# Gated cross-attention and quantized gated feed-forward block over sixteen batches

A Trainium2 kernel in raw Bass, and a series of changes to it. Each change is traced through the code, then its result is given.

For each of sixteen batches the kernel normalises `x`, computes scores of eight heads against the context, takes their row maxima, recomputes the scores transposed and shifted, and exponentiates and sums them with a column of ones. The tensor queue runs this as a software pipeline over eight PSUM banks: `bank_table` assigns a bank to each score, shifted score, transpose and weighted sum, and `bank_free` waits for the consumer of that bank's previous holder. The vector engine takes maxima and builds shifted queries, the scalar engine does the exponentials and PSUM copies, and Pool builds keys, queries and rounded weights. Sums go through DRAM on the sync queue to form reciprocals, after which the residual is normalised again and put through a gated feed-forward part in four chunks. Explicit semaphores order all engines.

## The inputs

The reference program's inputs, by name, type and shape:

~~~text
x: float32 [16, 128, 256]
ctx_2048: float32 [16, 128, 256]
g_xattn: float32 [1]
g_ffn: float32 [1]
L0_xattn_gamma: float32 []
L0_ffn_gate_w: float32 [256, 768]
L0_ffn_up_w: float32 [256, 768]
L0_ffn_down_w: float32 [768, 256]
L0_ffn_gate_scale: float32 [768]
L0_ffn_up_scale: float32 [768]
L0_ffn_down_scale: float32 [256]
~~~

## The kernel

This version passes the check below.

~~~python
import concourse.bass as bass
from concourse import mybir
from contextlib import ExitStack
NB = 16
D = 128
L = 256
NH = 8
DH = D // NH
P = 128
LT = L // P
NG = 4
PAR = 2
FILLS = LT * NG
LEAD = 15
ASIDE = 1
RING = 8
STEP = "stssttttssPTststst"
SLOTW = 32
CH = 4
NCH = NB // CH
TOK = CH * P
I = 768
IT = I // P
HT = L // P
WD = 2
EPS = 1e-5
E4M3_MIN_EXP = 2.0 ** -6
E4M3_MAGIC = 1.5 * 2.0 ** 20
HALF = HT * I // 2
HALF_BINADES = (1, 2, 4, 5, 6, 8)
HALF_ROUNDED = (2, 3, 5, 6, 7, 8)
def bank_table():
    total = NB * FILLS
    order = [("s", n) for n in range(LEAD - 3)] + [("T", 0)] + [("s", n) for n in range(LEAD - 3, LEAD)]
    for b in range(NB):
        at = {"s": FILLS * b + LEAD, "t": FILLS * b, "T": b + 1, "P": b - 1}
        for kind in STEP:
            if 0 <= at[kind] < (total if kind in "st" else NB):
                order.append((kind, at[kind]))
            at[kind] += 1
    order.append(("P", NB - 1))
    last_plain = order.index(("s", total - 1))
    table, held = {}, {}
    for at, (kind, n) in enumerate(order):
        bank = at % RING
        if at > last_plain:
            bank = 2 + at % (RING - 2)
        if kind == "t" and n >= total - FILLS:
            bank = 3 + n % 3
        if kind == "P" and n >= NB - 2:
            bank = 7
        table[kind, n] = bank, held.get(bank)
        held[bank] = kind, n
    return table, held
def build(nc, x, ctx, g_xattn, g_ffn, gamma, gate_w, up_w, down_w, gate_scale, up_scale, down_scale, out):
    f32, f32r, bf16, f16, u32 = (mybir.dt.float32, mybir.dt.float32r, mybir.dt.bfloat16,
                                 mybir.dt.float16, mybir.dt.uint32)
    ALU = mybir.AluOpType
    ACT = mybir.ActivationFunctionType
    AX = mybir.AxisListType
    es = ExitStack()
    with es:
        def sb(name, shape, dt=f32):
            return es.enter_context(nc.sbuf_tensor(name, shape, dt))
        def sem(name):
            return es.enter_context(nc.semaphore(name))
        def sems(name, n):
            return [sem(f"{name}{j}") for j in range(n)]
        u_scr = nc.dram_tensor("u_scr", (NB, NH, SLOTW, L), f32, kind="Internal").ap()
        r_scr = nc.dram_tensor("r_scr", (NB, NH, L), f32, kind="Internal").ap()
        ident = sb("ident", [P, P])
        mask = sb("mask", [P, PAR])
        one = sb("one", [P, PAR])
        mhalf = sb("mhalf", [P, CH])
        x_sb = sb("x_sb", [P, NB, L])
        c_sb = sb("c_sb", [P, NB, L])
        km = sb("km", [P, 4, PAR, L])
        qn = sb("qn", [P, 3, L])
        qm = sb("qm", [P, 2, PAR, L])
        nm = sb("nm", [P, 2, LT, P])
        p_t = sb("p_t", [P, 2, FILLS, PAR * L])
        v_t = sb("v_t", [P, 3, LT, NH, SLOTW])
        u_sb = sb("u_sb", [P, 2, PAR, L])
        u_n = sb("u_n", [P, 2, CH, L])
        r_n = sb("r_n", [P, 2, CH, L])
        s_sp = sb("s_sp", [P, 2, CH * NH * L // P])
        r_sp = sb("r_sp", [P, 2, CH * NH * L // P])
        r_inv = sb("r_inv", [P, 2, CH * NH * L // P])
        stats = sb("stats", [P, NB, 6])
        mv = sb("mv", [P, NB, 2])
        neg_m = sb("neg_m", [P, NB])
        veps = sb("veps", [P, NB])
        rstd = sb("rstd", [P, NB])
        stats2 = sb("stats2", [P, NB, 6])
        mv2 = sb("mv2", [P, NB, 2])
        veps2 = sb("veps2", [P, NB])
        rstd2 = sb("rstd2", [P, NB])
        neg_m2 = sb("neg_m2", [P, NB])
        shift2 = sb("shift2", [P, NB])
        xn2 = sb("xn2", [P, CH, L])
        gates = sb("gates", [P, 3])
        tanhs = sb("tanhs", [P, 2])
        c_att = sb("c_att", [P, 1])
        gs = sb("gs", [P, IT])
        us = sb("us", [P, IT])
        gs_half = sb("gs_half", [P, IT])
        gus = sb("gus", [P, IT])
        ds_row = sb("ds_row", [P, L])
        w_all = sb("w_all", [P, 3, HT * I])
        w_exp = sb("w_exp", [P, 3, HT * I])
        w_gu = sb("w_gu", [P, 2, HT * I], f16)
        wg, wu = (w_gu[:, m].rearrange("p (t n) -> p t n", t=HT) for m in range(2))
        wd = sb("wd", [P, IT, L], f32r)
        f_hi = sb("f_hi", [P, IT, TOK], f32r)
        f_lo = sb("f_lo", [P, IT, TOK], f32r)
        x_t = w_exp[:].rearrange("p m n -> p (m n)")[:, 0:NCH * HT * TOK].bitcast(f16).rearrange(
            "p (c a t n) -> p c a t n", c=NCH, a=2, t=HT)
        th, ga, fu = (sb(name, [P, 2, TOK]) for name in ("th", "ga", "fu"))
        yo, o_sb = (p_t[:, 1, CH * m:CH * (m + 1), :].rearrange("p (s a) n -> p s (a n)", s=2) for m in range(2))
        ps = es.enter_context(nc.psum_tensor("ps", [P, 8, 512], f32))
        PS_T, PS_Y = 4, 6
        PS_T0 = 0
        bank_of, last_use = bank_table()
        def gate_bank(n, m):
            return (2, 6)[m] if n == 0 else (0 if n % 2 else 2) + m
        GROUPS = ((0, 1), (1, 4), (4, 8), (8, 12), (12, 16))
        def group_of(b):
            return [n for n, (lo, hi) in enumerate(GROUPS) if lo <= b < hi][0]
        x_in = sems("x_in", len(GROUPS))
        c_in = sems("c_in", len(GROUPS))
        gates_in = sem("gates_in")
        scales_in = sem("scales_in")
        w_in = sems("w_in", 3)
        consts = sem("consts")
        masks_ok = sem("masks_ok")
        nm_ok = sem("nm_ok")
        tanh_ok = sem("tanh_ok")
        coef_ok = sem("coef_ok")
        st1_ok = sem("st1_ok")
        ag1_ok = sem("ag1_ok")
        v1_ok = sem("v1_ok")
        r1_ok = sem("r1_ok")
        qn_ok = sem("qn_ok")
        qm_ok = sem("qm_ok")
        k_ok = sem("k_ok")
        s_ok = sems("s_ok", NG)
        max_ok = sem("max_ok")
        m_ok = sem("m_ok")
        vt_sb = sem("vt_sb")
        st_ok = sems("st_ok", NG)
        exp_ok = sem("exp_ok")
        pv_ok = sem("pv_ok")
        u_ok = sem("u_ok")
        u_out = sems("u_out", 4)
        sum_in = sems("sum_in", 2)
        inv_ok = sem("inv_ok")
        rec_ok = sem("rec_ok")
        rec_out = sems("rec_out", 2)
        un_in = sems("un_in", 2)
        rn_in = sems("rn_in", 2)
        att_ok = sem("att_ok")
        x1_ok = sem("x1_ok")
        w_exp_ok = sem("w_exp_ok")
        w_mag = sem("w_mag")
        w_sum = sem("w_sum")
        w_ok = sem("w_ok")
        st2_ok = sem("st2_ok")
        ag2_ok = sem("ag2_ok")
        v2_ok = sem("v2_ok")
        r2_ok = sem("r2_ok")
        sh2_ok = sem("sh2_ok")
        n2_ok = sem("n2_ok")
        t_ok = sem("t_ok")
        hi_ok = sem("hi_ok")
        lo_ok = sem("lo_ok")
        gu_ok = sem("gu_ok")
        th_ok = sem("th_ok")
        ga_ok = sem("ga_ok")
        fu_ok = sem("fu_ok")
        fh_ok = sem("fh_ok")
        fl_ok = sem("fl_ok")
        fl_last = sem("fl_last")
        y_ok = sem("y_ok")
        yo_ok = sem("yo_ok")
        o_ok = sem("o_ok")
        last_ok = sem("last_ok")
        out_ok = sem("out_ok")
        block = es.enter_context(nc.Block())
        @block.sync
        def _(sp):
            def load(src, dst, done, n):
                lo, hi = GROUPS[n]
                sp.dma_start(dst[:, lo:hi, :], src[lo:hi].rearrange("b p l -> p b l")).then_inc(done[n], 16)
            for n in range(2):
                load(x, x_sb, x_in, n)
                load(ctx, c_sb, c_in, n)
            for j, src in enumerate((g_xattn, g_ffn, gamma)):
                sp.dma_start(gates[:, j:j + 1], src.rearrange("(a c) -> a c", c=1).broadcast_to([P, 1])
                             ).then_inc(gates_in, 16)
            for n in range(2, len(GROUPS)):
                load(x, x_sb, x_in, n)
                load(ctx, c_sb, c_in, n)
            for m, w in enumerate((gate_w, up_w, down_w)):
                src = w.rearrange("(t p) n -> p t n", p=P)
                sp.dma_start(w_all[:, m].rearrange("p (t n) -> p t n", t=src.shape[1]), src).then_inc(w_in[m], 16)
            for dst, src in ((gs, gate_scale), (us, up_scale)):
                sp.dma_start(dst[:], src.rearrange("(t p) -> p t", p=P),
                             allow_slow_non_contiguous=True).then_inc(scales_in, 16)
            sp.dma_start(ds_row[:], down_scale.rearrange("(a c) -> a c", a=1).broadcast_to([P, L])
                         ).then_inc(scales_in, 16)
            def save_u(b):
                sp.wait_ge(u_ok, b + 1)
                for e in range(PAR):
                    dst = u_scr[b].rearrange("(g e) r q -> g e r q", e=PAR)[:, e]
                    sp.dma_start(dst, u_sb[:, b % 2, e, :]
                                 ).then_inc(u_out[b % 4], 16)
            def load_sums(c):
                for b in range(CH * c, CH * (c + 1)):
                    sp.wait_ge(u_out[b % 4], 32 * (b // 4 + 1))
                if c >= 2:
                    sp.wait_ge(inv_ok, c - 1)
                sp.dma_start(s_sp[:, c % 2, :], u_scr[CH * c:CH * (c + 1), :, 0, :].rearrange("b h q -> (b h) q")
                             ).then_inc(sum_in[c % 2], 16)
            def load_heads(c):
                if c >= 2:
                    sp.wait_ge(x1_ok, c - 1)
                for j in range(CH):
                    sp.dma_start(u_n[:, c % 2, j, :], u_scr[CH * c + j, :, 1:1 + DH, :]).then_inc(un_in[c % 2], 16)
            def save_reciprocals(c):
                sp.wait_ge(rec_ok, c + 1)
                sp.dma_start(r_scr[CH * c:CH * (c + 1)].rearrange("b h q -> (b h) q"), r_sp[:, c % 2, :]
                             ).then_inc(rec_out[c % 2], 16)
            def load_reciprocals(c):
                sp.wait_ge(rec_out[c % 2], 16 * (c // 2 + 1))
                for j in range(CH):
                    src = r_scr[CH * c + j].rearrange("h (a q) -> h a q", a=1).broadcast_to([NH, DH, L])
                    sp.dma_start(r_n[:, c % 2, j, :], src).then_inc(rn_in[c % 2], 16)
            for b in range(NB):
                save_u(b)
                c, k = divmod(b, CH)
                if k == 3:
                    load_sums(c)
                    load_heads(c)
                if k == 1 and c > 0:
                    save_reciprocals(c - 1)
                    load_reciprocals(c - 1)
            save_reciprocals(NCH - 1)
            load_reciprocals(NCH - 1)
            def store(c):
                if c < NCH - 2:
                    sp.wait_ge(o_ok, c + 1)
                for q in range(CH):
                    if c >= NCH - 2:
                        sp.wait_ge(last_ok, 1 if c < NCH - 1 else 2 + q // 2)
                    sp.dma_start(out[CH * c + q], o_sb[:, c % 2, L * q:L * (q + 1)]).then_inc(out_ok, 16)
            for c in range(NCH):
                store(c)
            sp.wait_ge(out_ok, 16 * NB)
        @block.gpsimd
        def _(pool):
            nc.gpsimd.memset(ident[:], 0.0).then_inc(consts, 1)
            pool.wait_ge(consts, 1)
            nc.gpsimd.affine_select(out=ident[:], in_=ident[:], compare_op=ALU.not_equal, fill=1.0, base=0,
                                    pattern=[[-1, P]], channel_multiplier=1).then_inc(consts, 1)
            nc.gpsimd.memset(mhalf[:], -0.5).then_inc(consts, 1)
            pool.wait_ge(consts, 3)
            def pow_group(n):
                lo, hi = GROUPS[n]
                pool.wait_ge(ag1_ok, hi)
                nc.gpsimd.tensor_scalar(neg_m[:, lo:hi], mv[:, lo:hi, 0], -1.0, None, ALU.mult)
                nc.gpsimd.tensor_scalar(veps[:, lo:hi], mv[:, lo:hi, 1], EPS, None, ALU.add).then_inc(v1_ok, 1)
                pool.wait_ge(v1_ok, n + 1)
                nc.gpsimd.tensor_tensor(rstd[:, lo:hi], veps[:, lo:hi], mhalf[:, 0:hi - lo], ALU.pow).then_inc(r1_ok, 1)
            def keys(b):
                pool.wait_ge(masks_ok, 3)
                pool.wait_ge(c_in[group_of(b)], 16)
                if b >= 4:
                    pool.wait_ge(exp_ok, FILLS * (b - 3))
                for s in range(PAR):
                    nc.gpsimd.tensor_scalar(km[:, b % 4, s, :], c_sb[:, b, :], mask[:, 1 - s:2 - s], one[:, s:s + 1],
                                            ALU.mult, ALU.add).then_inc(k_ok, 1)
            def queries(b):
                pool.wait_ge(r1_ok, group_of(b) + 1)
                if b >= 3:
                    pool.wait_ge(qm_ok, PAR * (b - 2))
                nc.gpsimd.tensor_scalar(qn[:, b % 3, :], x_sb[:, b, :], neg_m[:, b:b + 1], rstd[:, b:b + 1],
                                        ALU.add, ALU.mult).then_inc(qn_ok, 1)
            keys(0)
            pow_group(0)
            queries(0)
            keys(1)
            pow_group(1)
            queries(1)
            nc.gpsimd.memset(v_t[:].rearrange("p s t h c -> p (s t h c)"), 0.0).then_inc(consts, 1)
            pool.wait_ge(consts, 4)
            nc.gpsimd.memset(v_t[:].rearrange("p s t h c -> p (s t h) c")[:, :, 0:1], 1.0).then_inc(consts, 1)
            def rounded(k):
                m, part = k // 2, slice(HALF * (k % 2), HALF * (k % 2 + 1))
                raw, exp = w_all[:, m, part], w_exp[:, m, part]
                to = wd[:].rearrange("p t n -> p (t n)")[:, part] if m == WD else w_gu[:, m, part]
                pool.wait_ge(w_exp_ok, k + 1)
                nc.gpsimd.tensor_scalar(exp, exp, E4M3_MIN_EXP, E4M3_MAGIC, ALU.max, ALU.mult).then_inc(w_mag, 1)
                pool.wait_ge(w_mag, k + 1)
                nc.gpsimd.tensor_tensor(raw, raw, exp, ALU.add).then_inc(w_sum, 1)
                pool.wait_ge(w_sum, k + 1)
                nc.gpsimd.tensor_tensor(to, raw, exp, ALU.subtract).then_inc(w_ok, 1)
            def attention(c):
                pool.wait_ge(un_in[c % 2], 16 * CH * (c // 2 + 1))
                pool.wait_ge(rn_in[c % 2], 16 * CH * (c // 2 + 1))
                u, r = (a[:, c % 2].rearrange("p h l -> p (h l)") for a in (u_n, r_n))
                nc.gpsimd.tensor_tensor(u, u, r, ALU.mult).then_inc(att_ok, 1)
                pool.wait_ge(att_ok, c + 1)
                x1 = x_sb[:, CH * c:CH * (c + 1), :].rearrange("p h l -> p (h l)")
                nc.gpsimd.tensor_tensor(x1, u, x1, ALU.add).then_inc(x1_ok, 1)
            def rstd_chunk(c):
                pool.wait_ge(ag2_ok, CH * (c + 1))
                at = slice(CH * c, CH * (c + 1))
                nc.gpsimd.tensor_scalar(neg_m2[:, at], mv2[:, at, 0], -1.0, None, ALU.mult)
                nc.gpsimd.tensor_scalar(veps2[:, at], mv2[:, at, 1], EPS, None, ALU.add).then_inc(v2_ok, 1)
                pool.wait_ge(v2_ok, c + 1)
                nc.gpsimd.tensor_tensor(rstd2[:, at], veps2[:, at], mhalf[:], ALU.pow).then_inc(r2_ok, 1)
                pool.wait_ge(r2_ok, c + 1)
                nc.gpsimd.tensor_tensor(shift2[:, at], neg_m2[:, at], rstd2[:, at], ALU.mult).then_inc(sh2_ok, 1)
            def norm_apply_first():
                for t in range(CH):
                    q = t
                    nc.gpsimd.tensor_scalar(xn2[:, q, :], x_sb[:, t, :], neg_m2[:, t:t + 1], rstd2[:, t:t + 1],
                                            ALU.add, ALU.mult).then_inc(n2_ok, 1)
            for b in range(NB):
                if b + 2 < NB:
                    if b + 2 in (2, 4, 8, 12) and group_of(b + 2) > 1:
                        pow_group(group_of(b + 2))
                    keys(b + 2)
                    queries(b + 2)
                if b in HALF_ROUNDED:
                    rounded(HALF_ROUNDED.index(b))
                if b == 9:
                    attention(0)
                if b == 12:
                    rstd_chunk(0)
                    norm_apply_first()
                if b == 13:
                    attention(1)
            rstd_chunk(1)
            attention(2)
            def result(c):
                pool.wait_ge(yo_ok, c + 1)
                x1 = x_sb[:, CH * c:CH * (c + 1), :].rearrange("p h l -> p (h l)")
                nc.gpsimd.tensor_tensor(o_sb[:, c % 2, :], yo[:, c % 2, :], x1, ALU.add).then_inc(o_ok, 1)
            for c in range(NCH):
                for it in range(IT):
                    if c == NCH - 1 and it == IT - 1:
                        break
                    n = IT * c + it
                    pool.wait_ge(fh_ok, n + 1)
                    nc.gpsimd.tensor_tensor(f_lo[:, it, :], fu[:, it % 2, :], f_hi[:, it, :].bitcast(f32),
                                            ALU.subtract).then_inc(fl_ok, 1)
                    if c == 0 and it == 4:
                        rstd_chunk(2)
                    if c == 1 and it == 2:
                        attention(3)
                    if c == 2 and it == 0:
                        rstd_chunk(3)
                    if it == 4 and 0 < c < NCH - 1:
                        result(c - 1)
        @block.scalar
        def _(act):
            act.wait_ge(gates_in, 48)
            nc.scalar.activation(tanhs[:], gates[:, 0:2], ACT.Tanh).then_inc(tanh_ok, 1)
            def v_out(b):
                act.wait_ge(consts, 5)
                act.wait_ge(qm_ok, PAR * (b + 1))
                if b >= 3:
                    act.wait_ge(pv_ok, b - 2)
                src = ps[:, bank_of["T", b][0], L:2 * L].rearrange("p (t h d) -> p t h d", t=LT, h=NH)
                nc.scalar.copy(v_t[:, b % 3, :, :, 1:1 + DH], src).then_inc(vt_sb, 1)
            def exps(b, i):
                n = FILLS * b + i
                act.wait_ge(st_ok[(n + ASIDE) % NG], n // NG + 1)
                if b >= 2 and i == 0:
                    act.wait_ge(pv_ok, b - 1)
                nc.scalar.activation(p_t[:, b % 2, i, :], ps[:, bank_of["t", n][0], :], ACT.Exp,
                                     scale=DH ** -0.5).then_inc(exp_ok, 1)
            def u_save(b):
                act.wait_ge(pv_ok, b + 1)
                if b >= 2:
                    act.wait_ge(u_out[(b - 2) % 4], 32 * ((b - 2) // 4 + 1))
                nc.scalar.copy(u_sb[:, b % 2].rearrange("p e q -> p (e q)"), ps[:, bank_of["P", b][0], :]).then_inc(u_ok, 1)
            def gate_tanh(n, it):
                act.wait_ge(gu_ok, n + 1)
                if n >= 2:
                    act.wait_ge(ga_ok, n - 1)
                nc.scalar.activation(th[:, it % 2, :], ps[:, gate_bank(n, 0), :], ACT.Tanh,
                                     scale=gs_half[:, it:it + 1]).then_inc(th_ok, 1)
            def fused_high(n, it):
                act.wait_ge(fu_ok, n + 1)
                nc.scalar.copy(f_hi[:, it, :], fu[:, it % 2, :]).then_inc(fh_ok, 1)
            def chunk_high(c):
                act.wait_ge(t_ok, c + 1)
                nc.scalar.copy(x_t[:, c, 0], ps[:, PS_T:PS_T + HT, :]).then_inc(hi_ok, 1)
            def norm_apply(c):
                act.wait_ge(sh2_ok, c + 1)
                act.wait_ge(t_ok, c)
                for q in range(CH):
                    t = CH * c + q
                    nc.scalar.activation(xn2[:, q, :], x_sb[:, t, :], ACT.Identity, bias=shift2[:, t:t + 1],
                                         scale=rstd2[:, t:t + 1]).then_inc(n2_ok, 1)
            v_out(0)
            for b in range(NB):
                for i in range(FILLS):
                    exps(b, i)
                    if i == 4 and b > 0:
                        u_save(b - 1)
                    if i == 4 and b + 1 < NB:
                        v_out(b + 1)
                    if i == 5 and b + 1 == NB:
                        act.wait_ge(coef_ok, 2)
                        gate_tanh(0, 0)
            for c in range(NCH):
                for it in range(IT):
                    n = IT * c + it
                    if n > 0:
                        gate_tanh(n, it)
                        fused_high(n - 1, (it - 1) % IT)
                    if n == 1:
                        u_save(NB - 1)
                    if it == 2 and c + 1 < NCH:
                        norm_apply(c + 1)
                    if it == 4 and c + 1 < NCH:
                        chunk_high(c + 1)
            fused_high(IT * NCH - 1, IT - 1)
        @block.vector
        def _(v):
            def stats_group(n):
                lo, hi = GROUPS[n]
                v.wait_ge(x_in[n], 16)
                for b in range(lo, hi):
                    nc.vector.bn_stats(stats[:, b, :], x_sb[:, b, :]).then_inc(st1_ok, 1)
                for b in range(lo, hi):
                    v.wait_ge(st1_ok, b + 1)
                    nc.vector.bn_aggr(mv[:, b, :], stats[:, b, :]).then_inc(ag1_ok, 1)
            def reduce_max(b, i):
                n = FILLS * b + i
                t, g = divmod(i, NG)
                v.wait_ge(s_ok[g], n // NG + 1)
                if b >= 2:
                    v.wait_ge(m_ok, b - 1)
                to = nm[:, b % 2, t, :].rearrange("p (g s r) -> p g s r", g=NG, s=PAR)
                nc.vector.tensor_reduce(to[:, g, :, 0],
                                        ps[:, bank_of["s", n][0], :].rearrange("p (e l) -> p e l", e=PAR),
                                        axis=AX.X, op=ALU.max, negate=True).then_inc(max_ok, 1)
            def shifted_queries(b):
                v.wait_ge(m_ok, b + 1)
                v.wait_ge(qn_ok, b + 1)
                if b >= 2:
                    v.wait_ge(exp_ok, FILLS * (b - 1))
                for e in range(PAR):
                    nc.vector.scalar_tensor_tensor(qm[:, b % 2, e, :], ps[:, bank_of["T", b][0], 0:L],
                                                   mask[:, 1 - e:2 - e], qn[:, b % 3, :],
                                                   ALU.mult, ALU.add).then_inc(qm_ok, 1)
            def binades(k):
                m, part = k // 2, slice(HALF * (k % 2), HALF * (k % 2 + 1))
                raw, exp = w_all[:, m, part], w_exp[:, m, part]
                v.wait_ge(w_in[m], 16)
                nc.vector.tensor_scalar(exp.bitcast(u32), raw.bitcast(u32), 0x7F800000, None,
                                        ALU.bitwise_and).then_inc(w_exp_ok, 1)
            def reciprocals(c):
                v.wait_ge(sum_in[c % 2], 16 * (c // 2 + 1))
                nc.vector.reciprocal(r_inv[:, c % 2, :], s_sp[:, c % 2, :]).then_inc(inv_ok, 1)
                v.wait_ge(inv_ok, c + 1)
                if c >= 2:
                    v.wait_ge(rec_out[c % 2], 16 * (c // 2))
                nc.vector.tensor_scalar(r_sp[:, c % 2, :], r_inv[:, c % 2, :], c_att[:, 0:1], None,
                                        ALU.mult).then_inc(rec_ok, 1)
            def norm_chunk(c):
                v.wait_ge(x1_ok, c + 1)
                tiles = range(CH * c, CH * (c + 1))
                for t in tiles:
                    nc.vector.bn_stats(stats2[:, t, :], x_sb[:, t, :]).then_inc(st2_ok, 1)
                for t in tiles:
                    v.wait_ge(st2_ok, t + 1)
                    nc.vector.bn_aggr(mv2[:, t, :], stats2[:, t, :]).then_inc(ag2_ok, 1)
            def chunk_low(c, bank=PS_T):
                v.wait_ge(hi_ok, c + 1)
                nc.vector.tensor_tensor(x_t[:, c, 1], ps[:, bank:bank + HT, :], x_t[:, c, 0],
                                        ALU.subtract).then_inc(lo_ok, 1)
            nc.vector.memset(nm[:].rearrange("p s t c -> p (s t c)"), 0.0).then_inc(nm_ok, 1)
            v.wait_ge(consts, 2)
            nc.vector.tensor_reduce(mask[:], ident[:].rearrange("p (g e d) -> p e g d", g=NG, e=PAR),
                                    axis=AX.XY, op=ALU.add).then_inc(masks_ok, 1)
            firsts = ident[:].rearrange("p (g s r) -> p g s r", g=NG, s=PAR)
            for s in range(PAR):
                nc.vector.tensor_reduce(one[:, s:s + 1], firsts[:, :, s, 0:1], axis=AX.XY,
                                        op=ALU.add).then_inc(masks_ok, 1)
            stats_group(0)
            stats_group(1)
            def between(b):
                if b == 0:
                    v.wait_ge(tanh_ok, 1)
                    nc.vector.tensor_tensor(c_att[:], tanhs[:, 0:1], gates[:, 2:3], ALU.mult).then_inc(coef_ok, 1)
                if b in (0, 3, 7):
                    stats_group({0: 2, 3: 3, 7: 4}[b])
                if b in HALF_BINADES:
                    binades(HALF_BINADES.index(b))
                if b in (7, 11, 15):
                    v.wait_ge(coef_ok, 1)
                    reciprocals((b - 7) // CH)
                if b == 9:
                    v.wait_ge(scales_in, 48)
                    nc.vector.tensor_scalar(ds_row[:], ds_row[:], tanhs[:, 1:2], None, ALU.mult)
                    nc.vector.tensor_scalar(gs_half[:], gs[:], 0.5, None, ALU.mult).then_inc(coef_ok, 1)
                    v.wait_ge(coef_ok, 2)
                    nc.vector.tensor_tensor(gus[:], gs_half[:], us[:], ALU.mult).then_inc(coef_ok, 1)
                if b == 12:
                    norm_chunk(0)
            v.wait_ge(nm_ok, 1)
            for b in range(NB):
                for i in range(FILLS):
                    reduce_max(b, i)
                    if i == 3 and b > 0:
                        between(b - 1)
                        shifted_queries(b - 1)
            shifted_queries(NB - 1)
            between(NB - 1)
            v.wait_ge(t_ok, 1)
            nc.vector.tensor_copy(x_t[:, 0, 0], ps[:, PS_T0:PS_T0 + HT, :]).then_inc(hi_ok, 1)
            chunk_low(0, PS_T0)
            norm_chunk(1)
            v.wait_ge(coef_ok, 3)
            def scale_out(c):
                v.wait_ge(y_ok, c + 1)
                if c >= 2:
                    v.wait_ge(o_ok, c - 1)
                scale = ds_row[:].rearrange("p (a b l) -> p a b l", a=1, b=1).broadcast_to([P, 2, 2, L])
                nc.vector.tensor_tensor(yo[:, c % 2, :].rearrange("p (a b l) -> p a b l", a=2, b=2),
                                        ps[:, PS_Y:PS_Y + 2, :].rearrange("p a (b l) -> p a b l", b=2),
                                        scale, ALU.mult).then_inc(yo_ok, 1)
            for c in range(NCH):
                for it in range(IT):
                    n = IT * c + it
                    v.wait_ge(th_ok, n + 1)
                    nc.vector.scalar_tensor_tensor(ga[:, it % 2, :], th[:, it % 2, :], 1.0,
                                                   ps[:, gate_bank(n, 0), :], ALU.add, ALU.mult).then_inc(ga_ok, 1)
                    v.wait_ge(ga_ok, n + 1)
                    if n >= 2:
                        v.wait_ge(fl_ok, n - 1)
                    nc.vector.scalar_tensor_tensor(fu[:, it % 2, :], ps[:, gate_bank(n, 1), :],
                                                   gus[:, it:it + 1], ga[:, it % 2, :],
                                                   ALU.mult, ALU.mult).then_inc(fu_ok, 1)
                    if c == 0 and it == 4:
                        reciprocals(3)
                    if c > 0 and it == 1:
                        scale_out(c - 1)
                    if c == NCH - 1 and it == 3:
                        v.wait_ge(yo_ok, c)
                        v.wait_ge(out_ok, 16 * CH * (c - 1))
                        x1 = x_sb[:, CH * (c - 1):CH * c, :].rearrange("p h l -> p (h l)")
                        nc.vector.tensor_tensor(o_sb[:, (c - 1) % 2, :], yo[:, (c - 1) % 2, :], x1,
                                                ALU.add).then_inc(last_ok, 1)
                    if it == 4 and c + 1 < NCH:
                        chunk_low(c + 1)
                    if (c, it) in ((0, 3), (1, 5)):
                        norm_chunk(c + 2)
            v.wait_ge(fh_ok, IT * NCH)
            nc.vector.tensor_tensor(f_lo[:, IT - 1, :], fu[:, (IT - 1) % 2, :], f_hi[:, IT - 1, :].bitcast(f32),
                                    ALU.subtract).then_inc(fl_last, 1)
            v.wait_ge(o_ok, NCH - 2)
            last = (NCH - 1) % 2
            for n in range(2):
                half = slice(2 * L * n, 2 * L * (n + 1))
                y, o = yo[:, last, half], o_sb[:, last, half]
                v.wait_ge(y_ok, NCH + n)
                nc.vector.tensor_tensor(y.rearrange("p (b l) -> p b l", b=2),
                                        ps[:, PS_Y + n, :].rearrange("p (b l) -> p b l", b=2),
                                        ds_row[:].rearrange("p (b l) -> p b l", b=1).broadcast_to([P, 2, L]),
                                        ALU.mult).then_inc(yo_ok, 1)
                v.wait_ge(yo_ok, NCH + n)
                t = CH * (NCH - 1) + 2 * n
                nc.vector.tensor_tensor(o, y, x_sb[:, t:t + 2, :].rearrange("p h l -> p (h l)"),
                                        ALU.add).then_inc(last_ok, 1)
        @block.tensor
        def _(pe):
            def bank_free(held):
                if held is not None and held[0] == "s":
                    pe.wait_ge(max_ok, held[1] + 1)
                if held is not None and held[0] == "t":
                    pe.wait_ge(exp_ok, held[1] + 1)
                if held is not None and held[0] == "T":
                    pe.wait_ge(qm_ok, PAR * (held[1] + 1))
                    pe.wait_ge(vt_sb, held[1] + 1)
                if held is not None and held[0] == "P":
                    pe.wait_ge(u_ok, held[1] + 1)
            def scores(n):
                if n >= FILLS * NB:
                    return
                b, i = divmod(n, FILLS)
                t, g = divmod(i, NG)
                if i == 0:
                    pe.wait_ge(k_ok, PAR * (b + 1))
                    pe.wait_ge(qn_ok, b + 1)
                bank, held = bank_of["s", n]
                bank_free(held)
                rows = slice(SLOTW * g, SLOTW * (g + 1))
                nc.tensor.matmul(ps[:, bank, :], qn[rows, b % 3, P * t:P * (t + 1)],
                                 km[rows, b % 4].rearrange("p e l -> p (e l)"), start=True, stop=True).then_inc(s_ok[g], 1)
            def scores_t(n):
                b, i = divmod(n, FILLS)
                t, g = i // NG, (i + ASIDE) % NG
                if i == 0:
                    pe.wait_ge(qm_ok, PAR * (b + 1))
                bank, held = bank_of["t", n]
                bank_free(held)
                rows = slice(SLOTW * g, SLOTW * (g + 1))
                for e in range(PAR):
                    last = nc.tensor.matmul(ps[:, bank, L * e:L * (e + 1)], km[rows, b % 4, 1 - e, P * t:P * (t + 1)],
                                            qm[rows, b % 2, e, :], start=True, stop=True)
                last.then_inc(st_ok[g], 1)
            def turn(b):
                pe.wait_ge(max_ok, FILLS * (b + 1))
                pe.wait_ge(c_in[group_of(b)], 16)
                bank, held = bank_of["T", b]
                bank_free(held)
                for t in range(LT):
                    nc.tensor.transpose(ps[:, bank, P * t:P * (t + 1)], nm[:, b % 2, t, :], ident[:])
                for t in range(LT):
                    last = nc.tensor.transpose(ps[:, bank, L + P * t:L + P * (t + 1)], c_sb[:, b, P * t:P * (t + 1)],
                                               ident[:])
                last.then_inc(m_ok, 1)
            def weighted(b):
                pe.wait_ge(exp_ok, FILLS * (b + 1))
                pe.wait_ge(vt_sb, b + 1)
                bank, held = bank_of["P", b]
                bank_free(held)
                for e in range(PAR):
                    for t in range(LT):
                        for g in range(NG):
                            i = NG * t + (g - ASIDE) % NG
                            last = nc.tensor.matmul(ps[SLOTW * g:SLOTW * (g + 1), bank, L * e:L * (e + 1)],
                                                    v_t[:, b % 3, t, PAR * g + e, :],
                                                    p_t[:, b % 2, i, L * e:L * (e + 1)],
                                                    start=(t == 0), stop=(t == LT - 1))
                last.then_inc(pv_ok, 1)
            def transposes(c, bank=PS_T):
                pe.wait_ge(n2_ok, CH * (c + 1))
                for q in range(CH):
                    for ht in range(HT):
                        last = nc.tensor.transpose(ps[:, bank + ht, P * q:P * (q + 1)],
                                                   xn2[:, q, P * ht:P * (ht + 1)], ident[:])
                last.then_inc(t_ok, 1)
            def gate_up(c, it):
                n = IT * c + it
                if it == 0:
                    pe.wait_ge(lo_ok, c + 1)
                if n >= 2:
                    pe.wait_ge(fu_ok, n - 1)
                for m, w in enumerate((wg, wu)):
                    for j in range(2 * HT):
                        ht, part = j // 2, j % 2
                        last = nc.tensor.matmul(ps[:, gate_bank(n, m), :], w[:, ht, P * it:P * (it + 1)],
                                                x_t[:, c, part, ht, :], start=(j == 0), stop=(j == 2 * HT - 1))
                last.then_inc(gu_ok, 1)
            pe.wait_ge(consts, 2)
            for n in range(LEAD - 3):
                scores(n)
            turn(0)
            for n in range(LEAD - 3, LEAD):
                scores(n)
            for b in range(NB):
                n, m = FILLS * b, FILLS * b + LEAD
                scores(m)
                scores_t(n)
                scores(m + 1)
                scores(m + 2)
                scores_t(n + 1)
                scores_t(n + 2)
                scores_t(n + 3)
                if b == NB - 1:
                    pe.wait_ge(w_ok, 6)
                    for half in range(2):
                        bank_free(last_use[gate_bank(0, half)])
                    gate_up(0, 0)
                scores_t(n + 4)
                scores(m + 3)
                scores(m + 4)
                if b > 0:
                    weighted(b - 1)
                if b + 1 < NB:
                    turn(b + 1)
                scores(m + 5)
                scores_t(n + 5)
                scores(m + 6)
                scores_t(n + 6)
                scores(m + 7)
                scores_t(n + 7)
                if b == NB - 2:
                    pe.wait_ge(max_ok, FILLS * NB)
                    for bank in range(PS_T0, PS_T0 + HT):
                        bank_free(last_use[bank])
                    transposes(0, PS_T0)
                if b == NB - 1:
                    gate_up(0, 1)
            weighted(NB - 1)
            def down(c, it):
                if c == NCH - 1 and it == IT - 1:
                    pe.wait_ge(fl_last, 1)
                else:
                    pe.wait_ge(fl_ok, IT * c + it + 1)
                if it == 0:
                    if c > 0:
                        pe.wait_ge(yo_ok, c)
                for q in range(CH):
                    for part, f in enumerate((f_hi, f_lo)):
                        last = nc.tensor.matmul(ps[:, PS_Y + q // 2, L * (q % 2):L * (q % 2 + 1)],
                                                f[:, it, P * q:P * (q + 1)], wd[:, it, :],
                                                start=(it == 0 and part == 0 and q % 2 == 0),
                                                stop=(it == IT - 1 and part == 1 and q % 2 == 1),
                                                skip_group_check=True)
                    if c == NCH - 1 and it == IT - 1 and q == 1:
                        last.then_inc(y_ok, 1)
                if it == IT - 1:
                    last.then_inc(y_ok, 1)
            for c in range(NCH):
                for it in range(IT):
                    if IT * c + it >= 2:
                        gate_up(c, it)
                    if c == 0 and it == 2:
                        pe.wait_ge(u_ok, NB)
                    if it >= 3:
                        down(c, it - 3)
                    elif c > 0:
                        down(c - 1, it + 3)
                    if it == 4 and c + 1 < NCH:
                        transposes(c + 1)
            for it in range(3, IT):
                down(NCH - 1, it)
_INS = ["x", "ctx_2048", "g_xattn", "g_ffn", "L0_xattn_gamma", "L0_ffn_gate_w", "L0_ffn_up_w", "L0_ffn_down_w",
        "L0_ffn_gate_scale", "L0_ffn_up_scale", "L0_ffn_down_scale"]
def kernel(**inputs):
    import numpy as np
    import concourse.bacc as bacc
    from concourse import mybir
    from concourse.bass_utils import run_bass_kernel_spmd
    nc = bacc.Bacc("TRN2", target_bir_lowering=False, num_devices=1)
    arrays, args = {}, []
    for name in _INS:
        a = np.ascontiguousarray(inputs[name])
        if a.ndim == 0:
            a = a.reshape(1)
        arrays[f"in_{name}"] = a
        args.append(nc.dram_tensor(f"in_{name}", a.shape, mybir.dt.from_np(a.dtype), kind="ExternalInput").ap())
    shape = (NB, D, L)
    result = nc.dram_tensor("out_x", shape, mybir.dt.float32, kind="ExternalOutput").ap()
    build(nc, *args, result)
    r = run_bass_kernel_spmd(nc, [arrays], core_ids=[0])
    return r.results[0]["out_x"]
~~~

## The check

Each version is built for the chip and then run in the instruction-level simulator with its race detector on. The run must end, and the outputs must be finite and agree with the reference within bounds. A version can fail by a data race (a PSUM bank conflict among them), a semaphore race, a deadlock, NaN or inf, wrong values, a read of memory that it has not written, or a refusal by the build. The simulator fills memory that was never written with NaN and refuses most reads of bytes that still belong to an earlier tile.

## Change 1, to the kernel above

~~~diff
--- before.py
+++ after.py
@@ -14,7 +14,7 @@
 LEAD = 15
 ASIDE = 1
 RING = 8
-STEP = "stssttttssPTststst"
+STEP = "ststtsstTtsstPttss"
 SLOTW = 32
 CH = 4
 NCH = NB // CH
@@ -27,8 +27,8 @@
 E4M3_MIN_EXP = 2.0 ** -6
 E4M3_MAGIC = 1.5 * 2.0 ** 20
 HALF = HT * I // 2
-HALF_BINADES = (1, 2, 4, 5, 6, 8)
-HALF_ROUNDED = (2, 3, 5, 6, 7, 8)
+HALF_BINADES = (1, 2, 4, 6, 8, 10)
+HALF_ROUNDED = (2, 4, 6, 8, 10, 11)
 def bank_table():
     total = NB * FILLS
     order = [("s", n) for n in range(LEAD - 3)] + [("T", 0)] + [("s", n) for n in range(LEAD - 3, LEAD)]
@@ -116,6 +116,7 @@
         x_t = w_exp[:].rearrange("p m n -> p (m n)")[:, 0:NCH * HT * TOK].bitcast(f16).rearrange(
             "p (c a t n) -> p c a t n", c=NCH, a=2, t=HT)
         th, ga, fu = (sb(name, [P, 2, TOK]) for name in ("th", "ga", "fu"))
+        idle = th[:, 0, 0:P].bitcast(bf16)
         yo, o_sb = (p_t[:, 1, CH * m:CH * (m + 1), :].rearrange("p (s a) n -> p s (a n)", s=2) for m in range(2))
         ps = es.enter_context(nc.psum_tensor("ps", [P, 8, 512], f32))
         PS_T, PS_Y = 4, 6
~~~

The change reorders the `STEP` string from which `bank_table` assigns PSUM banks, moves the iterations in `HALF_BINADES` and `HALF_ROUNDED`, and defines a view `idle` over `th`. Two things are to be checked: whether each predecessor that `bank_table` names is issued and drained before the tensor queue reuses its bank, and whether every `rounded` half follows its `binades` and precedes the `x_t` writes over `w_exp`.

Up to `last_plain`, `bank_table` gives bank `at % RING`, so a predecessor stands eight table entries earlier, while the tensor queue keeps its own order. Inside a full step, the ten pairs of entries j and j + 8 are issued at queue places 0/11, 1/7, 2/9, 4/12, 5/13, 3/10, 8/15, 6/17, 11/14 and 7/16; other predecessors lie in the step before. The tightest pair is 11/14, a score after `T`: its `qm_ok` and `vt_sb` need a score at 9, a fill at 7 and `P` at 10. After s 127 the table uses banks 2 to 7, and there too each predecessor is issued first: `T` 15 follows s 124, `P` 13 follows t 113, and t 121 follows `T` 15. The tail's `transposes(0, PS_T0)` waits for t 111 and s 125, last in banks 0 and 1. Each predecessor is drained first.

`rounded(k)` waits for `w_exp_ok` k + 1. Pool reaches it after `queries(b + 2)`, whose `qm_ok` of 2b implies `shifted_queries(b - 1)` and, before it, `between(b - 1)`: 1, 3, 5, 7, 9, 10 against binades at 1, 2, 4, 6, 8, 10. The first `x_t` write waits for `t_ok`, hence for `n2_ok` from Pool's b = 12; the last half is at b = 11 of that strict FIFO queue.

Verdict: it passes the check.

Result: the version passed the check.

## Change 2, to the kernel above

~~~diff
--- before.py
+++ after.py
@@ -369,7 +369,7 @@
             nc.scalar.activation(tanhs[:], gates[:, 0:2], ACT.Tanh).then_inc(tanh_ok, 1)
             def v_out(b):
                 act.wait_ge(consts, 5)
-                act.wait_ge(qm_ok, PAR * (b + 1))
+                act.wait_ge(m_ok, b + 1)
                 if b >= 3:
                     act.wait_ge(pv_ok, b - 2)
                 src = ps[:, bank_of["T", b][0], L:2 * L].rearrange("p (t h d) -> p t h d", t=LT, h=NH)
@@ -409,10 +409,10 @@
             for b in range(NB):
                 for i in range(FILLS):
                     exps(b, i)
+                    if i == 4 and b + 1 < NB:
+                        v_out(b + 1)
                     if i == 4 and b > 0:
                         u_save(b - 1)
-                    if i == 4 and b + 1 < NB:
-                        v_out(b + 1)
                     if i == 5 and b + 1 == NB:
                         act.wait_ge(coef_ok, 2)
                         gate_tanh(0, 0)
~~~

The change makes `v_out` wait on `m_ok` instead of `qm_ok`, and places `v_out(b + 1)` ahead of `u_save(b - 1)` in the scalar queue. Two things are to be checked: whether the reads of a `T` bank by `v_out` and `shifted_queries` stay apart in time, and whether `turn(b + 1)` can raise `m_ok` without needing the `u_ok` increment from `u_save(b - 1)`.

`turn(b)` fills columns 0 to L and L to 2L of one bank and raises `m_ok` once. `shifted_queries(b)` on the vector engine reads the first part after `m_ok` reaches b + 1. `v_out(b)` on the scalar engine reads the second part, now after the same count. For b = 0 the table index is 12, so the bank is 12 % 8 = 4. The vector queue has by then waited on the scalar engine only through `tanh_ok`, whose instruction stands before `v_out(0)`; `v_out(0)` itself waits for `consts` and `m_ok`. The two reads are unordered. The Trainium skill's PSUM page forbids two engines in one bank and quadrant at once, reads and disjoint columns included, and both reads span 128 partitions.

`turn(b + 1)` waits for `max_ok`, `c_in` and its bank's last holder, a score or, in step 14, t 112. `weighted(b - 1)` ahead of it waits for `exp_ok`, `vt_sb` and a score's `max_ok`. The `u_ok` from `u_save(b - 1)` is needed by later users of that bank, so this place has no circle. The shared `T` bank collides.

Verdict: it fails with a data race.

Result: the version failed with a data race.

~~~text
PsumBankConflict: PSUM bank conflict (core 0): DVE READ(ps) and the earlier Activation READ(ps) both use PSUM bank 4, partitions 0-31, and nothing orders them: the earlier instruction is Activation instruction #2 and engine DVE is only synchronized with Activation instructions through #1. Two engines may not access one 2048-byte PSUM bank within the same 32-partition quadrant at the same time, reads included and whether or not their bytes overlap (here partitions 0-127 on Activation and 0-127 on DVE): the bank is one single-ported RAM per partition and the hardware does not arbitrate. On trn2 the NEFF runs to completion and NRT reports TRAINIUM_NC_ERROR_TYPE_PSUM_COLLISION (NRT_EXEC_COMPLETED_WITH_ERR, code 1004), a colliding read can return corrupted data and a colliding Activation or DVE write is mostly dropped; measured for every pairing of a PE write, an Activation read or write and a DVE read or write in one block, clean across quadrants and across banks. Order the two with a semaphore wait, or put them on different banks. (neuron-cc's scheduler fences such pairs, in a pass concourse does not run; Tile serializes the accesses to each PSUM bank.)
[cut]
~~~

## Change 3, to the kernel above

~~~diff
--- before.py
+++ after.py
@@ -251,7 +251,7 @@
                     sp.wait_ge(o_ok, c + 1)
                 for q in range(CH):
                     if c >= NCH - 2:
-                        sp.wait_ge(last_ok, 1 if c < NCH - 1 else 2 + q // 2)
+                        sp.wait_ge(last_ok, 1 if c < NCH - 1 else (2, 2, 3, 4)[q])
                     sp.dma_start(out[CH * c + q], o_sb[:, c % 2, L * q:L * (q + 1)]).then_inc(out_ok, 16)
             for c in range(NCH):
                 store(c)
@@ -267,10 +267,10 @@
             def pow_group(n):
                 lo, hi = GROUPS[n]
                 pool.wait_ge(ag1_ok, hi)
-                nc.gpsimd.tensor_scalar(neg_m[:, lo:hi], mv[:, lo:hi, 0], -1.0, None, ALU.mult)
                 nc.gpsimd.tensor_scalar(veps[:, lo:hi], mv[:, lo:hi, 1], EPS, None, ALU.add).then_inc(v1_ok, 1)
                 pool.wait_ge(v1_ok, n + 1)
                 nc.gpsimd.tensor_tensor(rstd[:, lo:hi], veps[:, lo:hi], mhalf[:, 0:hi - lo], ALU.pow).then_inc(r1_ok, 1)
+                nc.gpsimd.tensor_scalar(neg_m[:, lo:hi], mv[:, lo:hi, 0], -1.0, None, ALU.mult).then_inc(r1_ok, 1)
             def keys(b):
                 pool.wait_ge(masks_ok, 3)
                 pool.wait_ge(c_in[group_of(b)], 16)
~~~

The change gives the final `store` per-tile `last_ok` thresholds of 2, 2, 3 and 4, and moves the `neg_m` computation to the end of `pow_group` with its own `r1_ok` increment. Two things are to be checked: whether `last_ok` reaches every count that `store` waits for, and whether the `r1_ok` threshold in `queries` covers both `rstd` and `neg_m` of its group.

The vector queue raises `last_ok` once at `c == NCH - 1 and it == 3` and twice in its closing `for n in range(2)`, three in all. `store(3)` now waits for 2, 2, 3 and 4, so its fourth DMA asks for a count that is not reached and the sync queue would stop there. That wait is the last store of the program, long after the first batch.

`pow_group(0)` now writes `veps`, then `rstd`, which takes `r1_ok` to 1, then `neg_m`, which takes it to 2. `queries(0)` follows directly on the same Pool queue; its `pool.wait_ge(r1_ok, group_of(b) + 1)` asks for 1, which `rstd` alone supplies, and it reads `neg_m[:, b:b + 1]`. The Trainium skill's GPSIMD page says that completion gates what waits on the semaphore and does not hold back the next Pool instruction, so issue order does not cover the write. Group 1's threshold of 2 is even met by group 0's increments. The read of `neg_m` races at batch 0, before any store is reached.

Verdict: it fails with a data race.

Result: the version failed with a data race.

~~~text
RaceCondition: Single-core race (core 0)
READ(neg_m) without proper synchronization with prior op WRITE(neg_m) which is Pool instruction #13, but this READ is only synchronized with Pool instructions through #12.
Prior Instruction I-231 :  PL TensorScalarPtr out=[dt.float32@neg_m_set:[[16, 128], [1, 1]]] in=[dt.float32@mv_set:[[32, 128], [2, 1]], -1] op0=AluOpType.mult reverse0=False op1=AluOpType.bypass reverse1=False apply_transpose=False is_tensor_scalar_addr=False is_scalar_tensor_tensor=False is_tensor_tensor_scan=False negate_second_output=False  update:S[r1_ok]++1
[cut]
~~~
